# A change to a kernel

A Trainium2 kernel in raw Bass. Each change is traced through the code before it is run; then its result is given, and at the end why.

## The inputs

The reference program's inputs, by name, type and shape:

~~~text
x: float32 [4, 512, 128]
ctx_1024: float32 [4, 32, 128]
L0_xattn_Wq: float32 [128, 128]
L0_xattn_Wk: float32 [128, 128]
L0_xattn_Wv: float32 [128, 128]
L0_xattn_gru_wih: float32 [384, 128]
L0_xattn_gru_whh: float32 [384, 128]
L0_xattn_gru_bih: float32 [384]
L0_xattn_gru_bhh: float32 [384]
L0_xattn_slot_norm_w: float32 [128]
L0_xattn_input_norm_w: float32 [128]
L0_ffn_Wg: float32 [128, 8]
L0_ffn_W1: float32 [8, 128, 512]
L0_ffn_W2: float32 [8, 512, 128]
~~~

## The kernel

This version passes the check below. Parts that the changes do not touch are left out, as marked.

~~~python
import concourse.bass as bass
from concourse import mybir
from contextlib import ExitStack
def slot_attention_and_switch_ffn(
    nc: bass.Bass,
    x: bass.AP,
    ctx_in: bass.AP,
    Wq: bass.AP,
    Wk: bass.AP,
    Wv: bass.AP,
    wih: bass.AP,
    whh: bass.AP,
    bih: bass.AP,
    bhh: bass.AP,
    slot_w: bass.AP,
    input_w: bass.AP,
    Wg: bass.AP,
    W1: bass.AP,
    W2: bass.AP,
    out: bass.AP,
):
    f32 = mybir.dt.float32
    f32r = mybir.dt.float32r
    bf16 = mybir.dt.bfloat16
    ALU = mybir.AluOpType
    ACT = mybir.ActivationFunctionType
    AX = mybir.AxisListType.X
    P = 128
    B, N, D = x.shape
    M = ctx_in.shape[1]
    G3 = wih.shape[0]
    E = Wg.shape[1]
    H = W1.shape[2]
    CAP = N // E
    NG = 2
    BG = B // NG
    C = N // P
    CG = BG * C
    J = H // P
    NP = E // 2
    KG = BG * M
    NH = N // 2
    HS = [(hf, i) for hf in range(2) for i in range(BG)]
    SQ = 32
    NB = NH // SQ
    ITERS = 3
    HALVES = ITERS * NG
    EPS_RMS = 1e-6
    EPS_ATT = 1e-6
    EPS_LN = 1e-5
    SCALE = float(D) ** -0.5
    STEPS = NG * NP
    DROPPED = 1024.0
    ctx = ExitStack()
    with ctx:
        def sb(name, shape, dt=f32):
            return ctx.enter_context(nc.sbuf_tensor(name, shape, dt))
        def sem(name):
            return ctx.enter_context(nc.semaphore(name))
        def sems(name, n):
            return [sem(f"{name}{i}") for i in range(n)]
        x_tok = sb("x_tok", [P, B * C, D])
        xn_tok = sb("xn_tok", [P, B * C, D])
        xT = sb("xT", [P, B, N])
        h = sb("h", [P, B, N])
        h2 = sb("h2", [P, B, N])
        Wq_t = sb("Wq_t", [P, D])
        bias_rows = sb("bias_rows", [6, D])
# ... lines 69 to 79 left out
        VW = [sb(f"VW{g}", [P, G3]) for g in range(NG)]
        W1_t = sb("W1_t", [P, E, H])
        W2_t = sb("W2_t", [P, E, J, D])
        ident = sb("ident", [P, P])
        ident_r = sb("ident_r", [P, P], f32r)
        center = sb("center", [P, P])
# ... lines 86 to 101 left out
        rho = [sb(f"rho{g}", [P, NB]) for g in range(NG)]
        rhoT = [sb(f"rhoT{g}", [P, NH]) for g in range(NG)]
        sc = [sb(f"sc{g}", [P, NH]) for g in range(NG)]
        smax = [sb(f"smax{g}", [P, 1]) for g in range(NG)]
        nmax = [sb(f"nmax{g}", [P, 1]) for g in range(NG)]
# ... lines 107 to 111 left out
        deni = [sb(f"deni{g}", [P, NB]) for g in range(NG)]
        attn = [sb(f"attn{g}", [P, NH]) for g in range(NG)]
        msT = attn
        r_b = sb("r_b", [P, B, N])
# ... lines 116 to 126 left out
        lsum = sb("lsum", [P, B * C])
        gate = sb("gate", [P, B * C])
        first = sb("first", [P, B * C, E])
        fmax = sb("fmax", [P, B * C])
# ... lines 131 to 144 left out
        y_rows = nc.dram_tensor("y_rows", [BG * E * CAP, D], f32)
        y_hi = sb("y_hi", [P, 2, B, D], f32r)
        y_lo = sb("y_lo", [P, 2, B, D], f32r)
        x2_tok = xn_tok
        xln = x_tok
        srow = q_b
        hid = [a[:, 0:BG, :].rearrange("p b n -> p (b n)").rearrange("p (e j s) -> p e j s", e=2, j=J)
               for a in (r_b, z_b)]
        xe = h2[:, :, :].rearrange("p b n -> p (b n)").rearrange("p (e b c) -> p e b c", e=E, b=B)
        oT = d_b
        res = h
        ps = ctx.enter_context(nc.psum_tensor("ps", [P, 8, N], f32))
        bank = [ps[:, i, :] for i in range(8)]
        gate_bank = [ps[:, 2 * i:2 * i + 2, :] for i in range(BG)]
        RV = [a[:, :, 0:NH] for a in gate_bank]
        HV = [a[:, :, NH:N] for a in gate_bank]
        ZV = [ps[:, 2 * (BG + i):2 * (BG + i) + 2, 0:NH] for i in range(BG)]
        sc_ps, ms_ps = bank[4][:, NH:N], bank[5][:, NH:N]
        sum_ps, den_ps = bank[6][:, NH:NH + 1], bank[7][:, NH:N]
        acc_bank = [bank[4], bank[5]]
        back2_bank = [bank[4], bank[5], bank[0], bank[1]]
        choice_bank = [bank[6], bank[0]]
        row_bank = [bank[4], bank[5]]
        disp_bank = [bank[2], bank[3], bank[0], bank[1]]
        x_bank = [bank[6], bank[7]]
        norm_bank = [ps[:, 6, :], ps[:, 7, :], ps[:, 6, :], None]
        late_x_bank = [bank[1], bank[0]]
        vw_bank = [bank[2], bank[3]]
        hid_bank = [bank[2], bank[3]]
        y_bank = [bank[6], bank[7]]
        back_bank = [bank[0], bank[1], bank[2], bank[3]]
        x_in = sems("x_in", B)
        ctx_in_s, wkv_in, wq_in, wih_in, whh_in = (sem(n) for n in ("ctx_ld", "wkv_ld", "wq_ld", "wih_ld", "whh_ld"))
        norms_in, bias_in, wg_in = sem("norms_ld"), sem("bias_ld"), sem("wg_ld")
        w1_in, w2_in = sem("w1_ld"), sem("w2_ld")
        out_done = sem("out_done")
        ysb, y_put, idx, y_zero = (sem(n) for n in ("ysb", "y_put", "idx", "y_zero"))
        y_got = sems("y_got", BG)
        pool_set, dve_set, fold_set = (sem(n) for n in ("pool_set", "dve_set", "fold_set"))
        xstat, xmv, xrstd, xnorm, xnT, hinit, xTp, xTc = (
            sem(n) for n in ("xstat", "xmv", "xrstd", "xnorm", "xnT", "hinit", "xTp", "xTc"))
        cssq, crho, cnorm, wtr, wtr_c, kv_p, kv_c, m_p, m_c, vw_p, vw_c, hb_set = (
            sem(n) for n in ("cssq", "crho", "cnorm", "wtr", "wtr_c", "kv_p", "kv_c", "m_p", "m_c", "vw_p", "vw_c", "hb_set"))
        names = ["h_ready", "sq", "ms", "msT", "mse", "rho", "rhoT", "smax", "nmax", "exp", "einv",
                 "den", "denT", "denc", "deni", "rdT", "attn", "omax", "fmx", "fold",
                 "rh", "xn", "zp", "tr", "hn", "hb", "q", "tz", "zh", "n", "c"]
        S = [{k: sem(f"{k}_{'AB'[g]}") for k in names} for g in range(NG)]
        x2T, x2P, x2st, x2mv, x2rs, x2nm, x2ln, x2c, xhi, xlv = (
            sem(n) for n in ("x2T", "x2P", "x2st", "x2mv", "x2rs", "x2nm", "x2ln", "x2c", "xhi", "xlv"))
        lgP, lmx, dl, gl, lx, ls, gt, fi, fm, mk, posP, pl = (
            sem(n) for n in ("lgP", "lmx", "dl", "gl", "lx", "ls", "gt", "fi", "fm", "mk", "posP", "pl"))
        dsp, xeP, xeC, srP, srC, cmb, hidP, hidC, yP, yh, yl, accP, accD, oTs, oTv, backP, go, fin = (
            sem(n) for n in ("dsp", "xeP", "xeC", "srP", "srC", "cmb", "hidP", "hidC", "yP", "yh", "yl",
                             "accP", "accD", "oTs", "oTv", "backP", "go", "fin"))
        block = ctx.enter_context(nc.Block())
        def batch(g, i):
            return BG * g + i
        def halves(a):
            return a.rearrange("p (f n) -> p f n", f=2)
        @block.sync
        def _(sp):
            def load_x(b):
                sp.dma_start(x_tok[:, b * C:(b + 1) * C, :],
                             x[b].rearrange("(c p) d -> p c d", p=P)).then_inc(x_in[b], 16)
            load_x(0)
            load_x(1)
            sp.dma_start(Wq_t[:, :], Wq).then_inc(wq_in, 16)
            sp.dma_start(whh_t[:, :, :], whh.rearrange("(a p) d -> p a d", p=P)).then_inc(whh_in, 16)
            sp.dma_start(bias_rows[0:3, :], bih.rearrange("(a d) -> a d", d=D)).then_inc(bias_in, 16)
            sp.dma_start(bias_rows[3:6, :], bhh.rearrange("(a d) -> a d", d=D)).then_inc(bias_in, 16)
            sp.dma_start(Wg_t[:, :], Wg).then_inc(wg_in, 16)
            sp.dma_start(wih_t[:, :, :], wih.rearrange("(a p) d -> p a d", p=P)).then_inc(wih_in, 16)
            load_x(2)
            load_x(3)
            sp.wait_ge(wih_in, 16)
            sp.dma_start(W1_t[:, :, :], W1.rearrange("e d h -> d e h")).then_inc(w1_in, 16)
            sp.dma_start(W2_t[:, :, :, :], W2.rearrange("e (j p) d -> p e j d", p=P)).then_inc(w2_in, 16)
            for k in range(NP):
                sp.wait_ge(ysb, k + 1)
                sp.dma_start(y_rows.ap().rearrange("(i k p) d -> k p i d", i=BG, p=P)[k],
                             y_sb[:, k, :, :]).then_inc(y_put, 16)
            for b in range(B):
                sp.wait_ge(fin, (C, 2 * C, 3 * C, 3 * C + 1)[b])
                sp.dma_start(out[b].rearrange("(c p) d -> p c d", p=P),
                             res[:, b, :].rearrange("p (c d) -> p c d", d=D)).then_inc(out_done, 16)
            sp.wait_ge(out_done, 16 * B)
        @block.gpsimd
        def _(pool):
            nc.gpsimd.memset(ident[:, :], 0.0).then_inc(pool_set, 1)
            nc.gpsimd.memset(tri[:, :], 1.0).then_inc(pool_set, 1)
            pool.wait_ge(pool_set, 2)
            nc.gpsimd.affine_select(out=ident[:, :], in_=ident[:, :], compare_op=ALU.not_equal, fill=1.0,
                                    base=0, pattern=[[-1, P]], channel_multiplier=1).then_inc(pool_set, 1)
            nc.gpsimd.affine_select(out=tri[:, :], in_=tri[:, :], compare_op=ALU.is_gt, fill=0.0,
                                    base=0, pattern=[[1, P]], channel_multiplier=-1).then_inc(pool_set, 1)
            nc.gpsimd.iota(slot_iota[:, :], [[1, N]], base=0, channel_multiplier=0,
                           allow_small_or_imprecise_dtypes=True).then_inc(pool_set, 1)
            nc.gpsimd.iota(pair_iota[:, :], [[P, NP]], base=0, channel_multiplier=1,
                           allow_small_or_imprecise_dtypes=True).then_inc(pool_set, 1)
            nc.gpsimd.iota(rev[:, :, :], [[0, CG], [-1, E]], base=E, channel_multiplier=0,
                           allow_small_or_imprecise_dtypes=True).then_inc(pool_set, 1)
            pool.wait_ge(pool_set, 4)
            for k in range(2):
                nc.gpsimd.tensor_copy(fold[:, k * KG:(k + 1) * KG], ident[:, 0:KG]).then_inc(fold_set, 1)
            pool.wait_ge(fold_set, 2)
            for k in range(2):
                nc.gpsimd.tensor_tensor(fold[:, k * KG:(k + 1) * KG], fold[:, k * KG:(k + 1) * KG],
                                        ident[:, KG:P], ALU.add).then_inc(fold_set, 1)
            pool.wait_ge(dve_set, 3)
            pool.wait_ge(cssq, 1)
            nc.gpsimd.tensor_scalar(rho_c[:, :], ssq[:, :], 1.0 / D, EPS_RMS, ALU.mult, ALU.add).then_inc(crho, 1)
            pool.wait_ge(crho, 1)
            nc.gpsimd.tensor_tensor(rho_c[:, :], rho_c[:, :], mhalf[:, 0:1], ALU.pow).then_inc(crho, 1)
            def x_rstd(b):
                cs = slice(b * C, (b + 1) * C)
                pool.wait_ge(xmv, (b + 1) * C)
                nc.gpsimd.tensor_scalar(rstd[:, cs], mv[:, cs, 1], 1.0, EPS_LN, ALU.mult, ALU.add).then_inc(xrstd, 1)
                pool.wait_ge(xrstd, 2 * b + 1)
                nc.gpsimd.tensor_tensor(rstd[:, cs], rstd[:, cs], mhalf[:, 0:C], ALU.pow).then_inc(xrstd, 1)
            x_rstd(0)
            x_rstd(1)
            def rho_step(g, t):
                s = S[g]
                pool.wait_ge(s["msT"], t + 1)
                nc.gpsimd.tensor_scalar(mse[g][:, :], msT[g][:, :].rearrange("p (j q) -> p j q", q=SQ)[:, :, 0],
                                        1.0, EPS_RMS, ALU.mult, ALU.add).then_inc(s["mse"], 1)
                pool.wait_ge(s["mse"], t + 1)
                nc.gpsimd.tensor_tensor(rho[g][:, :], mse[g][:, :], mhalf[:, 0:NB], ALU.pow).then_inc(s["rho"], 1)
            def x2_rstd(b):
                cs = slice(b * C, (b + 1) * C)
                pool.wait_ge(x2mv, (b + 1) * C)
                nc.gpsimd.tensor_scalar(rstd[:, cs], mv[:, cs, 1], 1.0, EPS_LN, ALU.mult, ALU.add).then_inc(x2rs, 1)
                pool.wait_ge(x2rs, 2 * b + 1)
                nc.gpsimd.tensor_tensor(rstd[:, cs], rstd[:, cs], mhalf[:, 0:C], ALU.pow).then_inc(x2rs, 1)
# ... lines 279 to 287 left out
            def fetch_rows(b):
                for n in range(b * C, (b + 1) * C):
                    nc.gpsimd.indirect_dma_start(
                        out=y_tok[:, n, :], out_offset=None, in_=y_rows.ap(),
                        in_offset=bass.IndirectOffsetOnAxis(ap=row_of[:, n:n + 1], axis=0),
                        bounds_check=BG * E * CAP - 1, oob_is_err=False).then_inc(y_got[b], 16)
# ... lines 294 to 299 left out
        def _(act):
# ... lines 301 to 305 left out
            act.wait_ge(pool_set, 4)
            nc.scalar.activation(ident_r[:, :], ident[:, :], ACT.Copy)
            def x_out(b):
                act.wait_ge(xTp, b + 1)
                nc.scalar.activation(xT[:, b, :], (x_bank[b] if b < 2 else late_x_bank[b - 2])[:, :],
                                     ACT.Copy).then_inc(xTc, 1)
            x_out(0)
            x_out(1)
            act.wait_ge(wtr, 3)
            nc.scalar.activation(WkvT[:, :, :], bank[0][:, 0:2 * P].rearrange("p (a d) -> p a d", d=D),
                                 ACT.Copy).then_inc(wtr_c, 1)
            act.wait_ge(wtr, 4)
            nc.scalar.activation(whhT[:, 0:2 * D], bank[1][:, 0:2 * D], ACT.Copy, scale=0.5)
            nc.scalar.activation(whhT[:, 2 * D:G3], bank[1][:, 2 * D:G3], ACT.Copy, scale=0.25).then_inc(wtr_c, 1)
            nc.scalar.activation(cols[:, 0:6], bank[1][:, G3:G3 + 6], ACT.Copy).then_inc(wtr_c, 1)
            act.wait_ge(kv_p, 1)
            nc.scalar.activation(kvT[:, :, :], bank[0][:, 0:2 * B * M].rearrange("p (a m) -> p a m", a=2),
                                 ACT.Copy).then_inc(kv_c, 1)
            def square(g, i, t):
                s, b = S[g], batch(g, i)
                act.wait_ge(s["h_ready"], BG * t + i + 1)
                nc.scalar.activation(h2[:, b, :], h[:, b, :], ACT.Square, scale=0.5).then_inc(s["sq"], 1)
            def first_slots(b):
                act.wait_ge(xnT, b + 1)
                if b < 3:
                    nc.scalar.activation(h[:, b, :], norm_bank[b], ACT.Copy, scale=2.0).then_inc(S[b // BG]["h_ready"], 1)
                else:
                    nc.scalar.activation(halves(h[:, b, :]), ZV[0], ACT.Copy, scale=2.0).then_inc(S[b // BG]["h_ready"], 1)
            def vw_out(g):
                act.wait_ge(vw_p, g + 1)
                nc.scalar.activation(VW[g][:, :], vw_bank[g][:, 0:G3], ACT.Copy).then_inc(vw_c, 1)
            def wih_out():
                act.wait_ge(wtr, 5)
                nc.scalar.activation(wihT[:, :], bank[2][:, 0:G3], ACT.Copy).then_inc(wtr_c, 1)
            def exps(g, t):
                s = S[g]
                act.wait_ge(s["nmax"], t + 1)
                nc.scalar.activation(ex[g][:, :], sc[g][:, :], ACT.Exp, bias=nmax[g][:, 0:1],
                                     accum_out=esum[g][:, 0:1]).then_inc(s["exp"], 1)
            def reset(g, i, t):
                s, b, k = S[g], batch(g, i), BG * t + i + 1
                act.wait_ge(s["rh"], k)
                nc.scalar.activation(halves(r_b[:, b, :]), RV[i], ACT.Tanh, bias=half_b[:, 0:1],
                                     scale=0.5).then_inc(s["tr"], 1)
            def bias_n(g, i, t):
                s, k = S[g], BG * t + i + 1
                act.wait_ge(s["hn"], k)
                nc.scalar.activation(HV[i], HV[i], ACT.Identity, bias=half_b[:, 2:3]).then_inc(s["hb"], 1)
            def update(g, i, t):
                s, b, k = S[g], batch(g, i), BG * t + BG - i
                act.wait_ge(s["zp"], k)
                nc.scalar.activation(halves(z_b[:, b, :]), ZV[i], ACT.Tanh, bias=half_b[:, 1:2],
                                     scale=0.5).then_inc(s["tz"], 1)
            def candidate(g, i, t):
                s, b, k = S[g], batch(g, i), BG * t + i + 1
                act.wait_ge(s["xn"], k)
                nc.scalar.activation(halves(n_b[:, b, :]), HV[i], ACT.Tanh, bias=cols[:, 2:3]).then_inc(s["n"], 1)
            def x2_out(b):
                cs = slice(b * C, (b + 1) * C)
                act.wait_ge(x2P, b + 1)
                nc.scalar.activation(x2_tok[:, cs, :], back2_bank[b][:, :].rearrange("p (c d) -> p c d", d=D),
                                     ACT.Copy).then_inc(x2c, 1)
            def x2_norm(b):
                act.wait_ge(x2nm, b + 1)
                for c in range(b * C, (b + 1) * C):
                    nc.scalar.activation(xln[:, c, :], x2_tok[:, c, :], ACT.Identity, bias=nmr[:, c:c + 1],
                                         scale=rstd[:, c:c + 1]).then_inc(x2ln, 1)
            def x_high(b):
                cs = slice(b * C, (b + 1) * C)
                act.wait_ge(x2ln, (b + 1) * C)
                nc.scalar.activation(x_hi[:, cs, :], xln[:, cs, :], ACT.Copy).then_inc(xhi, 1)
            def gate_exp(g):
                cs = slice(g * CG, (g + 1) * CG)
                act.wait_ge(gl, g + 1)
                nc.scalar.activation(lex[:, cs, :], lg[:, cs, :], ACT.Exp).then_inc(lx, 1)
            def dispatched_out(b):
                act.wait_ge(xeP, b + 1)
                nc.scalar.activation(xe[:, :, b, :], disp_bank[b][:, :].rearrange("p (e c) -> p e c", c=CAP),
                                     ACT.Copy).then_inc(xeC, 1)
            def rows_out(b):
                act.wait_ge(srP, b - BG + 1)
                nc.scalar.activation(srow[:, b, :], row_bank[b % BG][:, :], ACT.Copy).then_inc(srC, 1)
            def gelu_table():
                act.wait_ge(dve_set, 3)
                nc.scalar.activation(gelu_one[:, :], mhalf[:, 0:1], ACT.Gelu_apprx_tanh)
# ... lines 391 to 439 left out
            def gelu(s):
                if s == 1:
                    act.wait_ge(x2T, B)
                if s >= 2:
                    act.wait_ge(yP, s - 1)
                for e in range(2):
                    act.wait_ge(hidP, 2 * s + e + 1)
                    nc.scalar.activation(hid[s % 2][:, e, :, :],
                                         hid_bank[e][:, :].rearrange("p (j s) -> p j s", j=J),
                                         ACT.Gelu_apprx_tanh).then_inc(hidC, 1)
            def y_out(s):
                act.wait_ge(yP, s + 1)
                nc.scalar.activation(y_sb[:, s, :, :],
                                     y_bank[s % 2][:, 0:BG * D].rearrange("p (b d) -> p b d", d=D),
                                     ACT.Copy).then_inc(ysb, 1)
            def y_high(s):
                act.wait_ge(yP, s + 1)
                if s >= NP + 2:
                    act.wait_ge(accP, s - NP - 1)
                nc.scalar.activation(y_hi[:, s % 2, 0:BG, :],
                                     y_bank[s % 2][:, 0:BG * D].rearrange("p (b d) -> p b d", d=D),
                                     ACT.Copy).then_inc(yh, 1)
            def summed_out(b):
                act.wait_ge(accD, b - BG + 1)
                nc.scalar.activation(oT[:, b, :], acc_bank[b % BG][:, :], ACT.Copy).then_inc(oTs, 1)
            x2_out(2)
            gelu(0)
            x2_out(3)
            gelu(1)
            y_out(0)
            x2_norm(2)
            gelu(2)
            x_high(2)
            x2_norm(3)
            x_high(3)
            y_out(1)
            gelu(3)
            y_out(2)
            y_out(3)
            dispatched_out(2)
            dispatched_out(3)
            rows_out(2)
            rows_out(3)
            gelu(4)
            for s in range(NP, STEPS):
                if s + 1 < STEPS:
                    gelu(s + 1)
                else:
                    gate_exp(1)
                y_high(s)
            summed_out(2)
            act.wait_ge(gt, 2)
            act.wait_ge(backP, B - BG)
            for c in range(C):
                n = (B - 1) * C + c
                nc.scalar.activation(oT[:, B - 1, c * P:(c + 1) * P], back_bank[B - 1][:, c * P:(c + 1) * P],
                                     ACT.Copy, scale=gate[:, n:n + 1]).then_inc(go, 1)
        @block.vector
        def _(dve):
            v = nc.vector
            v.memset(mean_w[:, :], 1.0 / D).then_inc(dve_set, 1)
            v.memset(ones_b[:, :], 1.0).then_inc(dve_set, 1)
            v.memset(mhalf[:, :], -0.5).then_inc(dve_set, 1)
            dve.wait_ge(pool_set, 4)
            v.tensor_scalar(center[:, :], ident[:, :], -1.0 / D, None, ALU.add).then_inc(dve_set, 1)
            dve.wait_ge(ctx_in_s, 16)
            v.tensor_tensor_reduce(out=ctx_sq[:, :], in0=ctx_t[:, :], in1=ctx_t[:, :], scale=1.0, scalar=0.0,
                                   op0=ALU.mult, op1=ALU.add, accum_out=ssq[:, 0:1]).then_inc(cssq, 1)
            def x_stats(b):
                dve.wait_ge(x_in[b], 16)
                for c in range(b * C, (b + 1) * C):
                    v.bn_stats(stats[:, c, :], x_tok[:, c, :]).then_inc(xstat, 1)
                for c in range(b * C, (b + 1) * C):
                    dve.wait_ge(xstat, c + 1)
                    v.bn_aggr(mv[:, c, :], stats[:, c, :]).then_inc(xmv, 1)
            def x_norm(b):
                dve.wait_ge(xrstd, 2 * b + 2)
                for c in range(b * C, (b + 1) * C):
                    v.tensor_scalar(xn_tok[:, c, :], x_tok[:, c, :], mv[:, c, 0:1], rstd[:, c:c + 1],
                                    ALU.subtract, ALU.mult).then_inc(xnorm, 1)
            x_stats(0)
# ... lines 521 to 533 left out
            def squares(g, t):
                dve.wait_ge(S[g]["ms"], t + 1)
                v.transpose(msT[g][:, :], ms_ps).then_inc(S[g]["msT"], 1)
            def spread_rho(g, t):
                s = S[g]
                dve.wait_ge(s["rho"], t + 1)
                v.transpose(rhoT[g][:, :].rearrange("p (j q) -> p j q", q=SQ),
                            rho[g][:, :].unsqueeze(2).broadcast_to([P, NB, SQ])).then_inc(s["rhoT"], 1)
            def scaled_scores(g, t):
                s = S[g]
                dve.wait_ge(s["rhoT"], t + 1)
                if g == 1:
                    dve.wait_ge(S[0]["tz"], BG * (t + 1))
                elif t > 0:
                    dve.wait_ge(S[1]["tz"], BG * t)
                v.tensor_tensor_reduce(out=sc[g][:, :], in0=sc_ps, in1=rhoT[g][:, :], scale=1.0,
                                       scalar=-3.0e38, op0=ALU.mult, op1=ALU.max,
                                       accum_out=smax[g][:, 0:1]).then_inc(s["smax"], 1)
            def maxima(g, t):
                s = S[g]
                dve.wait_ge(s["smax"], t + 1)
                v.tensor_scalar(omax[g][:, :], smax[g][KG:P, :], -1.0, None, ALU.mult).then_inc(s["omax"], 1)
                dve.wait_ge(s["omax"], t + 1)
                v.scalar_tensor_tensor(out=nmax[g][0:KG, :], in0=smax[g][0:KG, :], scalar=-1.0, in1=omax[g][:, :],
                                       op0=ALU.mult, op1=ALU.min).then_inc(s["fmx"], 1)
                dve.wait_ge(s["fmx"], t + 1)
                v.tensor_copy(nmax[g][KG:P, :], nmax[g][0:KG, :]).then_inc(s["nmax"], 1)
            def softmax_scale(g, t):
                s = S[g]
                dve.wait_ge(s["fold"], t + 1)
                v.reciprocal(einv[g][:, :], sum_ps).then_inc(s["einv"], 1)
            def inv_denominators(g, t):
                s = S[g]
                dve.wait_ge(s["den"], t + 1)
                v.transpose(msT[g][:, :], den_ps).then_inc(s["denT"], 1)
                dve.wait_ge(s["denT"], t + 1)
                v.tensor_scalar(denc[g][:, :], msT[g][:, :].rearrange("p (j q) -> p j q", q=SQ)[:, :, 0],
                                EPS_ATT, None, ALU.add).then_inc(s["denc"], 1)
                dve.wait_ge(s["denc"], t + 1)
                v.reciprocal(deni[g][:, :], denc[g][:, :]).then_inc(s["deni"], 1)
            def spread_inv(g, t):
                s = S[g]
                dve.wait_ge(s["deni"], t + 1)
                v.transpose(rhoT[g][:, :].rearrange("p (j q) -> p j q", q=SQ),
                            deni[g][:, :].unsqueeze(2).broadcast_to([P, NB, SQ])).then_inc(s["rdT"], 1)
            def attention(g, t):
                s = S[g]
                dve.wait_ge(s["rdT"], t + 1)
                v.scalar_tensor_tensor(out=attn[g][:, :], in0=ex[g][:, :], scalar=einv[g][:, 0:1],
                                       in1=rhoT[g][:, :], op0=ALU.mult, op1=ALU.mult).then_inc(s["attn"], 1)
            def reset_hn(g, i, t):
                s, b, k = S[g], batch(g, i), BG * t + i + 1
                dve.wait_ge(s["tr"], k)
                dve.wait_ge(s["hb"], k)
                v.scalar_tensor_tensor(out=HV[i], in0=halves(r_b[:, b, :]), scalar=1.0, in1=HV[i],
                                       op0=ALU.add, op1=ALU.mult).then_inc(s["q"], 1)
            def kept_slots(g, i, t):
                s, b, k = S[g], batch(g, i), BG * t + i + 1
                dve.wait_ge(s["tz"], BG * t + BG - i)
                v.scalar_tensor_tensor(out=d_b[:, b, :], in0=z_b[:, b, :], scalar=1.0, in1=h[:, b, :],
                                       op0=ALU.add, op1=ALU.mult).then_inc(s["zh"], 1)
            def weigh_n(g, i, t):
                s, b, k = S[g], batch(g, i), BG * t + i + 1
                dve.wait_ge(s["tz"], BG * t + BG - i)
                dve.wait_ge(s["n"], k)
                v.scalar_tensor_tensor(out=n_b[:, b, :], in0=z_b[:, b, :], scalar=-1.0, in1=n_b[:, b, :],
                                       op0=ALU.add, op1=ALU.mult).then_inc(s["c"], 1)
            def new_slots(g, i, t):
                s, b, k = S[g], batch(g, i), BG * t + i + 1
                dve.wait_ge(s["c"], k)
                dve.wait_ge(s["zh"], BG * t + BG - i)
                v.scalar_tensor_tensor(out=h[:, b, :], in0=d_b[:, b, :], scalar=0.5, in1=n_b[:, b, :],
                                       op0=ALU.mult, op1=ALU.subtract).then_inc(s["h_ready"], 1)
            def final_x(b):
                g, i = b // BG, b % BG
                dve.wait_ge(xTc, b + 1)
                dve.wait_ge(S[g]["h_ready"], BG * ITERS + i + 1)
                v.scalar_tensor_tensor(out=xT[:, b, :], in0=h[:, b, :], scalar=0.5, in1=xT[:, b, :],
                                       op0=ALU.mult, op1=ALU.add).then_inc(x2T, 1)
            def half_biases():
                dve.wait_ge(wtr_c, 3)
                v.tensor_tensor(half_b[:, 0:2], cols[:, 0:2], cols[:, 3:5], ALU.add).then_inc(hb_set, 1)
                dve.wait_ge(hb_set, 1)
                v.tensor_scalar(half_b[:, 0:2], half_b[:, 0:2], 0.5, None, ALU.mult).then_inc(hb_set, 1)
                v.tensor_scalar(half_b[:, 2:3], cols[:, 5:6], 0.5, None, ALU.mult).then_inc(hb_set, 1)
            def x2_stats(b):
                dve.wait_ge(x2c, b + 1)
                for c in range(b * C, (b + 1) * C):
                    v.bn_stats(stats[:, c, :], x2_tok[:, c, :]).then_inc(x2st, 1)
                for c in range(b * C, (b + 1) * C):
                    dve.wait_ge(x2st, c + 1)
                    v.bn_aggr(mv[:, c, :], stats[:, c, :]).then_inc(x2mv, 1)
            def x2_shift(b):
                cs = slice(b * C, (b + 1) * C)
                dve.wait_ge(x2rs, 2 * b + 2)
                v.scalar_tensor_tensor(out=nmr[:, cs], in0=mv[:, cs, 0], scalar=-1.0, in1=rstd[:, cs],
                                       op0=ALU.mult, op1=ALU.mult).then_inc(x2nm, 1)
            def x_low(b):
                cs = slice(b * C, (b + 1) * C)
                dve.wait_ge(xhi, b + 1)
                v.tensor_tensor(x_lo[:, cs, :], xln[:, cs, :], x_hi[:, cs, :].bitcast(f32),
                                ALU.subtract).then_inc(xlv, 1)
            def wide(a, cs):
                return a[:, cs].unsqueeze(2).broadcast_to([P, cs.stop - cs.start, E])
            def choices(g):
                return choice_bank[g][:, 0:CG * E].rearrange("p (c e) -> p c e", e=E)
# ... lines 640 to 652 left out
            def place(g):
# ... lines 654 to 660 left out
                v.scalar_tensor_tensor(out=slot0[:, cs], in0=fmax[:, cs], scalar=-float(CAP), in1=posr[:, cs],
                                       op0=ALU.mult, op1=ALU.add).then_inc(pl, 1)
                dve.wait_ge(pl, 6 * g + 4)
                v.scalar_tensor_tensor(out=slot[:, cs], in0=slot0[:, cs], scalar=float(CAP * E), in1=over[:, cs],
                                       op0=ALU.add, op1=ALU.add).then_inc(pl, 1)
                dve.wait_ge(pl, 6 * g + 5)
                v.tensor_copy(slot_r[:, cs], slot[:, cs]).then_inc(pl, 1)
            def dispatch_hot(b):
                if b >= 2:
                    dve.wait_ge(xeP, b - 1)
                for c in range(C):
                    v.tensor_scalar(disp[:, b % 2, c, :], slot_iota[:, :], slot[:, b * C + c:b * C + c + 1], None,
                                    ALU.is_equal).then_inc(dsp, 1)
            def scale_logits(g):
                cs = slice(g * CG, (g + 1) * CG)
                dve.wait_ge(x2rs, 2 * BG * (g + 1))
                v.tensor_tensor(lg[:, cs, :], lg[:, cs, :], wide(rstd, cs), ALU.mult).then_inc(gl, 1)
            def gates(g):
                cs = slice(g * CG, (g + 1) * CG)
                dve.wait_ge(lx, g + 1)
                v.reduce_sum(lsum[:, cs], lex[:, cs, :], AX).then_inc(ls, 1)
                dve.wait_ge(ls, g + 1)
                v.reciprocal(gate[:, cs], lsum[:, cs]).then_inc(gt, 1)
            half_biases()
            x_stats(2)
# ... lines 686 to 742 left out
            def combine_hot(s):
                g, k = divmod(s, NP)
                if k >= 2:
                    dve.wait_ge(accP, k - 1)
                for b in range(BG * g, BG * (g + 1)):
                    dve.wait_ge(srC, b - BG + 1)
                    v.tensor_scalar(comb[s % 2][:, b, :], srow[:, b, :], pair_iota[:, k:k + 1], None,
                                    ALU.is_equal).then_inc(cmb, 1)
            def y_low(s):
                dve.wait_ge(yh, s - NP + 1)
                if s >= NP + 2:
                    dve.wait_ge(accP, s - NP - 1)
                v.tensor_tensor(y_lo[:, s % 2, 0:BG, :],
                                y_bank[s % 2][:, 0:BG * D].rearrange("p (b d) -> p b d", d=D),
                                y_hi[:, s % 2, 0:BG, :].bitcast(f32), ALU.subtract).then_inc(yl, 1)
            def source_rows(i):
                cs = slice(i * C, (i + 1) * C)
                dve.wait_ge(pl, 5)
                v.tensor_scalar(row_of[:, cs], slot[:, cs], float(i * E * CAP), None, ALU.add).then_inc(idx, 1)
            def gated_rows(b):
                dve.wait_ge(y_got[b], 16 * C)
                for n in range(b * C, (b + 1) * C):
                    c = n - b * C
                    v.scalar_tensor_tensor(out=res[:, b, c * D:(c + 1) * D], in0=y_tok[:, n, :],
                                           scalar=gate[:, n:n + 1], in1=x2_tok[:, n, :],
                                           op0=ALU.mult, op1=ALU.add).then_inc(fin, 1)
            def gated_out(b):
                dve.wait_ge(backP, b - BG + 1)
                for c in range(C):
                    n = b * C + c
                    v.scalar_tensor_tensor(out=res[:, b, c * D:(c + 1) * D], in0=back_bank[b][:, c * D:(c + 1) * D],
                                           scalar=gate[:, n:n + 1], in1=x2_tok[:, n, :],
                                           op0=ALU.mult, op1=ALU.add).then_inc(fin, 1)
            source_rows(0)
            source_rows(1)
            x2_stats(2)
            x2_stats(3)
            choose(1)
            x2_shift(2)
            x2_shift(3)
            place(1)
            dispatch_hot(2)
            x_low(2)
            dispatch_hot(3)
            x_low(3)
            scale_logits(1)
            combine_hot(4)
            combine_hot(5)
            y_low(4)
            y_low(5)
            combine_hot(6)
            dve.wait_ge(gt, 1)
            gated_rows(0)
            y_low(6)
            combine_hot(7)
            gated_rows(1)
            y_low(7)
            gates(1)
            dve.wait_ge(accD, BG)
            v.tensor_copy(oT[:, B - 1, :], acc_bank[BG - 1][:, :]).then_inc(oTv, 1)
            dve.wait_ge(gt, 2)
            gated_out(B - 2)
            dve.wait_ge(go, C)
            v.tensor_tensor(res[:, B - 1, :], oT[:, B - 1, :],
                            x2_tok[:, (B - 1) * C:B * C, :].rearrange("p c d -> p (c d)"), ALU.add).then_inc(fin, 1)
        @block.tensor
        def _(pe):
            mm = nc.tensor.matmul
            tr = nc.tensor.transpose
            def keep_clock(n, to=2):
                for _ in range(n):
                    mm(bank[to][:, 0:N], ones_b[:, :], ones_b[:, 0:1].broadcast_to([P, N]), start=True, stop=True)
            pe.wait_ge(dve_set, 2)
            keep_clock(7)
            pe.wait_ge(pool_set, 4)
            def x_T(b):
                pe.wait_ge(x_in[b], 16)
                if b == 2:
                    pe.wait_ge(S[1]["n"], BG * ITERS)
                to = x_bank[b] if b < 2 else late_x_bank[b - 2]
                for c in range(C):
                    last = tr(to[:, c * P:(c + 1) * P], x_tok[:, b * C + c, :], ident[:, :])
                last.then_inc(xTp, 1)
            def norm_T(b):
                if b < 2:
                    pe.wait_ge(xTc, b + 1)
                if b == 2:
                    pe.wait_ge(S[0]["h_ready"], 1)
                if b == 3:
                    pe.wait_ge(S[0]["smax"], 1)
                pe.wait_ge(xnorm, (b + 1) * C)
                for c in range(C):
                    to = norm_bank[b][:, c * P:(c + 1) * P] if b < 3 else ZV[0][:, c // 2, c % 2 * P:(c % 2 + 1) * P]
                    last = tr(to, xn_tok[:, b * C + c, :], ident[:, :])
                last.then_inc(xnT, 1)
            x_T(0)
            keep_clock(1)
            pe.wait_ge(norms_in, 32)
            tr(bank[1][:, 0:2], norm_rows[:, :], ident[0:2, 0:2]).then_inc(wtr, 1)
            pe.wait_ge(cnorm, 1)
            tr(bank[3][:, 0:P], ctx_n[:, :], ident[:, :]).then_inc(wtr, 1)
            x_T(1)
            keep_clock(1)
            pe.wait_ge(wkv_in, 32)
            tr(bank[0][:, 0:P], Wk_t[:, :], ident[:, :])
            tr(bank[0][:, P:2 * P], Wv_t[:, :], ident[:, :]).then_inc(wtr, 1)
            pe.wait_ge(m_c, 1)
            pe.wait_ge(whh_in, 16)
            pe.wait_ge(bias_in, 32)
            for a in range(3):
                tr(bank[1][:, a * P:(a + 1) * P], whh_t[:, a, :], ident[:, :])
            tr(bank[1][:, G3:G3 + 6], bias_rows[:, :], ident[0:6, 0:6]).then_inc(wtr, 1)
            keep_clock(1)
            pe.wait_ge(m_c, 2)
# ... lines 857 to 860 left out
            for a in range(3):
                last = tr(bank[2][:, a * P:(a + 1) * P], wih_t[:, a, :], ident[:, :])
            last.then_inc(wtr, 1)
            pe.wait_ge(wq_in, 16)
# ... lines 865 to 870 left out
            def v_wih(g):
                if g == 0:
                    pe.wait_ge(wtr_c, 4)
                if g == 1:
                    pe.wait_ge(m_c, 4)
                for hf, i in HS:
                    b, p = batch(g, i), hf * KG + i * M
                    last = mm(vw_bank[g][p:p + M, 0:G3], kvT[:, 1, b * M:(b + 1) * M], wihT[:, :],
                              start=True, stop=True)
                last.then_inc(vw_p, 1)
            def scores(g, t):
                s = S[g]
                pe.wait_ge(s["h_ready"], BG * (t + 1))
                if t == 0 and g == 1:
                    pe.wait_ge(S[0]["smax"], 1)
                for hf, i in HS:
                    b, p = batch(g, i), hf * KG + i * M
                    mm(sc_ps[p:p + M, :], Msc[:, b * M:(b + 1) * M], h[:, b, hf * NH:(hf + 1) * NH],
                       start=True, stop=True)
            def mean_squares(g, t):
                s = S[g]
                pe.wait_ge(s["sq"], BG * (t + 1))
                if t == 0 and g == 1:
                    pe.wait_ge(S[0]["msT"], 1)
                for hf, i in HS:
                    b, p = batch(g, i), hf * KG + i * M
                    last = mm(ms_ps[p:p + M, :], mean_w[:, :], h2[:, b, hf * NH:(hf + 1) * NH],
                              start=True, stop=True)
                last.then_inc(s["ms"], 1)
            def exp_sums(g, t):
                s = S[g]
                pe.wait_ge(s["exp"], t + 1)
                if t == 0 and g == 0:
                    pe.wait_ge(S[1]["h_ready"], 1)
                mm(sum_ps, fold[:, :], esum[g][:, 0:1], start=False, stop=True,
                   skip_group_check=True).then_inc(s["fold"], 1)
            def denominators(g, t):
                s = S[g]
                pe.wait_ge(s["einv"], t + 1)
                for k in range(P // M):
                    rows = slice(k * M, (k + 1) * M)
                    last = mm(den_ps[rows, :], einv[g][rows, 0:1].broadcast_to([M, M]), ex[g][rows, :],
                              start=False, stop=True, skip_group_check=True)
                last.then_inc(s["den"], 1)
            def gate_free(g, i, t):
                if g == 1:
                    pe.wait_ge(S[0]["n"], BG * t + i + 1)
                elif t > 0:
                    pe.wait_ge(S[1]["n"], BG * (t - 1) + i + 1)
            def slots_r(g, i, t):
                s, b = S[g], batch(g, i)
                gate_free(g, i, t)
                pe.wait_ge(s["h_ready"], BG * t + i + 1)
                for hf in range(2):
                    mm(RV[i][:, hf, :], whhT[:, 0:P], h[:, b, hf * NH:(hf + 1) * NH], start=True, stop=False,
                       skip_group_check=True)
            def slots_n(g, i, t):
                s, b = S[g], batch(g, i)
                for hf in range(2):
                    last = mm(HV[i][:, hf, :], whhT[:, 2 * P:3 * P], h[:, b, hf * NH:(hf + 1) * NH], start=False,
                              stop=False, skip_group_check=True)
                last.then_inc(s["hn"], 1)
            def slots_z(g, i, t, parts=(0, 1)):
# ... lines 934 to 945 left out
                for hf in parts:
                    mm(ZV[i][:, hf, :], whhT[:, P:2 * P], h[:, b, hf * NH:(hf + 1) * NH], start=True, stop=False,
                       skip_group_check=True)
            def attn_gate(g, i, gate, to):
                b = batch(g, i)
                for hf in range(2):
                    p = hf * KG + i * M
                    last = mm(to[:, hf, :], VW[g][p:p + M, gate * P:(gate + 1) * P], attn[g][p:p + M, :],
                              start=False, stop=True, skip_group_check=True)
                return last
            def attn_r(g, t):
                pe.wait_ge(S[g]["attn"], t + 1)
                pe.wait_ge(S[g]["hb"], BG * (t + 1))
                for i in range(BG):
                    attn_gate(g, i, 0, RV[i]).then_inc(S[g]["rh"], 1)
            def attn_z(g, t):
                for i in reversed(range(BG)):
                    attn_gate(g, i, 1, ZV[i]).then_inc(S[g]["zp"], 1)
            def attn_n(g, t):
                pe.wait_ge(S[g]["q"], BG * (t + 1))
                for i in range(BG):
                    attn_gate(g, i, 2, HV[i]).then_inc(S[g]["xn"], 1)
            def x2_back(b):
                if b < 2:
                    pe.wait_ge(S[1]["tz"], BG * ITERS)
                pe.wait_ge(x2T, b + 1)
                for c in range(C):
                    last = tr(back2_bank[b][:, c * P:(c + 1) * P], xT[:, b, c * P:(c + 1) * P], ident[:, :])
                last.then_inc(x2P, 1)
            def logits(b):
                g, i = divmod(b, BG)
                if g == 0:
                    pe.wait_ge(S[1]["tz"], BG * ITERS)
                else:
                    pe.wait_ge(x2c, BG + 1)
                for c in range(C):
                    last = mm(choice_bank[g][:, (i * C + c) * E:(i * C + c + 1) * E], xT[:, b, c * P:(c + 1) * P],
                              Wg_c[:, :], start=True, stop=True)
                last.then_inc(lgP, 1)
            def positions(g):
                pe.wait_ge(mk, g + 1)
                to = choice_bank[g][:, 0:CG * E].rearrange("p (b c) -> p b c", b=BG)
                of = mask[:, g * CG:(g + 1) * CG, :].rearrange("p (b c) e -> p b (c e)", b=BG)
                for k in range(1, C):
                    mm(to[:, :, k * E:C * E], ones_b[:, :], of[:, :, 0:(C - k) * E], start=(k == 1),
                       stop=False, skip_group_check=True)
                mm(to, tri[:, :], of, start=False, stop=True, skip_group_check=True).then_inc(posP, 1)
            def slot_rows(b):
                g = b // BG
                pe.wait_ge(pl, 6 * g + 6)
                pe.wait_ge(x2c, BG)
                for c in range(C):
                    last = mm(row_bank[b % BG][:, c * P:(c + 1) * P],
                              slot_r[:, b * C + c:b * C + c + 1].broadcast_to([P, P]),
                              ident_r[:, :], start=True, stop=True)
                last.then_inc(srP, 1)
            def dispatch(b):
                if b < BG:
# ... lines 1004 to 1006 left out
                for part in (x_hi, x_lo):
                    pe.wait_ge(xhi if part is x_hi else xlv, b + 1)
                    for c in range(C):
                        if part is x_hi:
                            pe.wait_ge(dsp, b * C + c + 1)
                        last = mm(disp_bank[b][:, :], part[:, b * C + c, :], disp[:, b % 2, c, :],
                                  start=(c == 0 and part is x_hi), stop=(c == C - 1 and part is x_lo))
                last.then_inc(xeP, 1)
            norm_T(1)
            v_wih(0)
# ... lines 1017 to 1061 left out
            x_T(3)
            keep_clock(2, to=7)
            positions(0)
            keep_clock(12, to=7)
            dispatch(0)
            dispatch(1)
            def up(s):
                g, k = divmod(s, NP)
                for e in range(2):
                    ex_ = 2 * k + e
                    n = 2 * s + e
                    if n >= 2:
                        pe.wait_ge(hidC, n - 1)
                    rhs = xe[:, ex_, BG * g:BG * (g + 1), :].rearrange("p b c -> p (b c)")
                    for j in range(J):
                        last = mm(hid_bank[e][:, j * BG * CAP:(j + 1) * BG * CAP],
                                  W1_t[:, ex_, j * P:(j + 1) * P], rhs, start=True, stop=True)
                    last.then_inc(hidP, 1)
            def down(s):
                k = s % NP
                pe.wait_ge(hidC, 2 * (s + 1))
                if s >= NP + 2:
                    pe.wait_ge(yl, s - NP - 1)
                elif s >= 2:
                    pe.wait_ge(ysb, s - 1)
                for i in range(BG):
                    for j in range(J):
                        for e in range(2):
                            last = mm(y_bank[s % 2][e * CAP:(e + 1) * CAP, i * D:(i + 1) * D],
                                      hid[s % 2][:, e, j, i * CAP:(i + 1) * CAP], W2_t[:, 2 * k + e, j, :],
                                      start=(j == 0), stop=(j == J - 1))
                last.then_inc(yP, 1)
            def combine(s):
                g, k = divmod(s, NP)
                pe.wait_ge(yl, k + 1)
                for i in range(BG):
                    pe.wait_ge(cmb, BG * k + i + 1)
                    for part in (y_hi, y_lo):
                        last = mm(acc_bank[i][:, :], part[:, s % 2, i, :], comb[s % 2][:, BG * g + i, :],
                                  start=(k == 0 and part is y_hi), stop=(k == NP - 1 and part is y_lo))
                    if k == NP - 1:
                        last.then_inc(accD, 1)
                    elif i == BG - 1:
                        last.then_inc(accP, 1)
            def back(b):
                if b == B - 1:
                    pe.wait_ge(oTv, 1)
                else:
                    pe.wait_ge(oTs, b - BG + 1)
                for c in range(C):
                    last = tr(back_bank[b][:, c * P:(c + 1) * P], oT[:, b, c * P:(c + 1) * P], ident[:, :])
                last.then_inc(backP, 1)
            pe.wait_ge(w1_in, 16)
            pe.wait_ge(w2_in, 16)
            x2_back(2)
            pe.wait_ge(xeC, BG)
            up(0)
            x2_back(3)
            up(1)
            logits(2)
            logits(3)
            down(0)
            positions(1)
            up(2)
            down(1)
            up(3)
            down(2)
            down(3)
            dispatch(2)
            dispatch(3)
            slot_rows(2)
            slot_rows(3)
            pe.wait_ge(xeC, B)
            up(4)
            up(5)
            down(4)
# ... lines 1138 to 1148 left out
_INS = ["x", "ctx_1024", "L0_xattn_Wq", "L0_xattn_Wk", "L0_xattn_Wv", "L0_xattn_gru_wih", "L0_xattn_gru_whh",
        "L0_xattn_gru_bih", "L0_xattn_gru_bhh", "L0_xattn_slot_norm_w", "L0_xattn_input_norm_w",
        "L0_ffn_Wg", "L0_ffn_W1", "L0_ffn_W2"]
def kernel(**inputs):
# ... lines 1153 to 1158 left out
    for name in _INS:
        a = _np.ascontiguousarray(inputs[name])
        arrays[f"in_{name}_dram"] = a
        args.append(nc.dram_tensor(f"in_{name}_dram", a.shape, _mybir.dt.from_np(a.dtype), kind="ExternalInput").ap())
    shape = tuple(inputs["x"].shape)
    args.append(nc.dram_tensor("out_0_dram", shape, _mybir.dt.float32, kind="ExternalOutput").ap())
# ... lines 1165 to 1168 left out
~~~

## The check

Each version is built for the chip and then run in the instruction-level simulator with its race detector on. The run must end, and the outputs must be finite and agree with the reference within bounds. A version can fail by a data race, a semaphore race, a deadlock, NaN or inf, wrong values, a read of memory that it has not written, or a refusal by the build. The simulator fills memory that was never written with NaN and refuses most reads of bytes that still belong to an earlier tile. The race detector takes semaphore waits and drains, with what follows from them, as order. Queue order serves between TensorE's matmuls and transposes, except in the row-tile case below; on another engine it does not order a compute instruction's write after an earlier compute instruction's read, whatever the distance. It also counts as data races, when nothing orders them, two engines on one PSUM bank and 32-partition quadrant, reads included; two matmuls from different row tiles of one tiling mode into one bank and quadrant; and two Pool instructions in which different Q7 cores both read or both write the same 16 partitions, the cores being counted from each operand's start partition. A wait on an engine's compute instruction covers its earlier compute instructions. Most reads of SBUF or PSUM bytes last written under another tensor's name are refused, padding included.

## Change 1, to the kernel above

~~~diff
--- before.py
+++ after.py
@@ -41,6 +41,7 @@
     KG = BG * M
     NH = N // 2
     HS = [(hf, i) for hf in range(2) for i in range(BG)]
+    SLOT_HALF = [slice(0, NH), slice(NH, N)]
     SQ = 32
     NB = NH // SQ
     ITERS = 3
@@ -172,7 +173,7 @@
         vw_bank = [bank[2], bank[3]]
         hid_bank = [bank[2], bank[3]]
         y_bank = [bank[6], bank[7]]
-        back_bank = [bank[0], bank[1], bank[2], bank[3]]
+        back_bank = [[bank[2], bank[3]], [bank[0], bank[1]]]
         x_in = sems("x_in", B)
         ctx_in_s, wkv_in, wq_in, wih_in, whh_in = (sem(n) for n in ("ctx_ld", "wkv_ld", "wq_ld", "wih_ld", "whh_ld"))
         norms_in, bias_in, wg_in = sem("norms_ld"), sem("bias_ld"), sem("wg_ld")
@@ -193,9 +194,9 @@
             sem(n) for n in ("x2T", "x2P", "x2st", "x2mv", "x2rs", "x2nm", "x2ln", "x2c", "xhi", "xlv"))
         lgP, lmx, dl, gl, lx, ls, gt, fi, fm, mk, posP, pl = (
             sem(n) for n in ("lgP", "lmx", "dl", "gl", "lx", "ls", "gt", "fi", "fm", "mk", "posP", "pl"))
-        dsp, xeP, xeC, srP, srC, cmb, hidP, hidC, yP, yh, yl, accP, accD, oTs, oTv, backP, go, fin = (
+        dsp, xeP, xeC, srP, srC, cmb, hidP, hidC, yP, yh, yl, accP, accD, oTs, backP, fin = (
             sem(n) for n in ("dsp", "xeP", "xeC", "srP", "srC", "cmb", "hidP", "hidC", "yP", "yh", "yl",
-                             "accP", "accD", "oTs", "oTv", "backP", "go", "fin"))
+                             "accP", "accD", "oTs", "backP", "fin"))
         block = ctx.enter_context(nc.Block())
         def batch(g, i):
             return BG * g + i
@@ -223,11 +224,16 @@
                 sp.wait_ge(ysb, k + 1)
                 sp.dma_start(y_rows.ap().rearrange("(i k p) d -> k p i d", i=BG, p=P)[k],
                              y_sb[:, k, :, :]).then_inc(y_put, 16)
-            for b in range(B):
-                sp.wait_ge(fin, (C, 2 * C, 3 * C, 3 * C + 1)[b])
+            for b in range(B - 1):
+                sp.wait_ge(fin, C * (b + 1))
                 sp.dma_start(out[b].rearrange("(c p) d -> p c d", p=P),
                              res[:, b, :].rearrange("p (c d) -> p c d", d=D)).then_inc(out_done, 16)
-            sp.wait_ge(out_done, 16 * B)
+            for k in range(2):
+                cs = slice(2 * k, 2 * k + 2)
+                sp.wait_ge(fin, C * (B - 1) + 2 * k + 2)
+                sp.dma_start(out[B - 1].rearrange("(c p) d -> p c d", p=P)[:, cs, :],
+                             res[:, B - 1, :].rearrange("p (c d) -> p c d", d=D)[:, cs, :]).then_inc(out_done, 16)
+            sp.wait_ge(out_done, 16 * (B + 1))
         @block.gpsimd
         def _(pool):
             nc.gpsimd.memset(ident[:, :], 0.0).then_inc(pool_set, 1)
@@ -461,7 +467,8 @@
                                      ACT.Copy).then_inc(yh, 1)
             def summed_out(b):
                 act.wait_ge(accD, b - BG + 1)
-                nc.scalar.activation(oT[:, b, :], acc_bank[b % BG][:, :], ACT.Copy).then_inc(oTs, 1)
+                for cs in SLOT_HALF:
+                    nc.scalar.activation(oT[:, b, cs], acc_bank[b % BG][:, cs], ACT.Copy).then_inc(oTs, 1)
             x2_out(2)
             gelu(0)
             x2_out(3)
@@ -488,12 +495,7 @@
                     gate_exp(1)
                 y_high(s)
             summed_out(2)
-            act.wait_ge(gt, 2)
-            act.wait_ge(backP, B - BG)
-            for c in range(C):
-                n = (B - 1) * C + c
-                nc.scalar.activation(oT[:, B - 1, c * P:(c + 1) * P], back_bank[B - 1][:, c * P:(c + 1) * P],
-                                     ACT.Copy, scale=gate[:, n:n + 1]).then_inc(go, 1)
+            summed_out(3)
         @block.vector
         def _(dve):
             v = nc.vector
@@ -767,10 +769,10 @@
                                            scalar=gate[:, n:n + 1], in1=x2_tok[:, n, :],
                                            op0=ALU.mult, op1=ALU.add).then_inc(fin, 1)
             def gated_out(b):
-                dve.wait_ge(backP, b - BG + 1)
                 for c in range(C):
                     n = b * C + c
-                    v.scalar_tensor_tensor(out=res[:, b, c * D:(c + 1) * D], in0=back_bank[b][:, c * D:(c + 1) * D],
+                    dve.wait_ge(backP, 2 * ((n - BG * C) // 2) + 2)
+                    v.scalar_tensor_tensor(out=res[:, b, c * D:(c + 1) * D], in0=back_bank[b - BG][c // 2][:, c % 2 * D:(c % 2 + 1) * D],
                                            scalar=gate[:, n:n + 1], in1=x2_tok[:, n, :],
                                            op0=ALU.mult, op1=ALU.add).then_inc(fin, 1)
             source_rows(0)
@@ -798,13 +800,9 @@
             gated_rows(1)
             y_low(7)
             gates(1)
-            dve.wait_ge(accD, BG)
-            v.tensor_copy(oT[:, B - 1, :], acc_bank[BG - 1][:, :]).then_inc(oTv, 1)
             dve.wait_ge(gt, 2)
-            gated_out(B - 2)
-            dve.wait_ge(go, C)
-            v.tensor_tensor(res[:, B - 1, :], oT[:, B - 1, :],
-                            x2_tok[:, (B - 1) * C:B * C, :].rearrange("p c d -> p (c d)"), ALU.add).then_inc(fin, 1)
+            gated_out(2)
+            gated_out(3)
         @block.tensor
         def _(pe):
             mm = nc.tensor.matmul
@@ -1104,13 +1102,10 @@
                     elif i == BG - 1:
                         last.then_inc(accP, 1)
             def back(b):
-                if b == B - 1:
-                    pe.wait_ge(oTv, 1)
-                else:
-                    pe.wait_ge(oTs, b - BG + 1)
                 for c in range(C):
-                    last = tr(back_bank[b][:, c * P:(c + 1) * P], oT[:, b, c * P:(c + 1) * P], ident[:, :])
-                last.then_inc(backP, 1)
+                    pe.wait_ge(oTs, 2 * (b - BG) + c // 2 + 1)
+                    to = back_bank[b - BG][c // 2][:, c % 2 * P:(c % 2 + 1) * P]
+                    tr(to, oT[:, b, c * P:(c + 1) * P], ident[:, :]).then_inc(backP, 1)
             pe.wait_ge(w1_in, 16)
             pe.wait_ge(w2_in, 16)
             x2_back(2)
~~~

### Trace

1. Hunks in order.
   - Constant `SLOT_HALF`: column ranges 0:NH and NH:N.
   - `back_bank`: from four banks indexed by b to two pairs, [2,3] for batch 2 and [0,1] for batch 3.
   - Semaphores `oTv` and `go` are removed.
   - SP: output DMAs for b = 0..2 at `C * (b + 1)`, then two half DMAs for batch 3; the final wait is `16 * (B + 1)`.
   - ACT `summed_out`: two copies per batch, two `oTs` increments; the tail calls `summed_out(3)` instead of the scaled copies.
   - DVE `gated_out`: a `backP` wait per slice and new bank indexing; the tail drops the `oT` copy and the final add, and calls `gated_out(3)`.
   - PE `back`: an `oTs` wait and a `backP` increment per transpose.

2. Sizes. `bank` slices are [128, N] float32 of one PSUM bank, and 512 floats fill 2 KiB, so N = 512, C = 4, NH = 256. The printed B-indexed lists and the calls `combine_hot(4)` to `combine_hot(7)` give B = 4, BG = 2, NP = 4, STEPS = 8. D = P = 128. `SLOT_HALF` is 0:256 and 256:512, and it is defined after `NH`.

3. `oTs` counts. ACT runs `summed_out(2)`: `act.wait_ge(accD, 1)`, copy columns 0:256 (oTs 1), copy 256:512 (oTs 2). `summed_out(3)` waits accD 2 and gives oTs 3 and 4. PE waits `2 * (b - BG) + c // 2 + 1`: batch 2 gives 1, 1, 2, 2 and batch 3 gives 3, 3, 4, 4. Transposes c = 0, 1 read columns 0:256 and c = 2, 3 read 256:512. Each count matches the half that holds its bytes.

4. Does `accD` 2 really mean bank 5 is finished? `combine(7)` has k = 3 = NP-1, so i = 0 increments after bank 4 and i = 1 after bank 5, with the increment on the last matmul of each. ACT reads bank 4 while PE still writes bank 5, a different bank. The removed DVE copy leaves ACT as the only reader of bank 5.

5. ACT now writes `oT[:, 3, :]`, which is `d_b[:, 3, :]`. Earlier DVE wrote and read these bytes in `kept_slots` and `new_slots`. Does anything order ACT after those reads? `summed_out(3)` waits accD, which PE increments after `combine` waited `yl` and `cmb`, both incremented by DVE instructions far later in its queue. A wait covers earlier instructions on that engine, so the write is ordered. The tensor is the same, so no foreign name is involved.

6. `backP` counts. PE increments once per transpose, 1..8. DVE waits `2 * ((n - 8) // 2) + 2`: n = 8, 9 → 2; n = 10, 11 → 4; n = 12, 13 → 6; n = 14, 15 → 8. Batch 2 slices c = 0, 1 are in bank 2 and c = 2, 3 in bank 3; batch 3 uses banks 0 and 1 likewise. When DVE starts on bank 2 both writes there are complete, and PE goes on in bank 3. The same holds for each later bank: no bank is written again by a printed line. PE/DVE collision through an early half closes here.

7. Are banks 2 and 3 free when `back(2)` begins? They are `hid_bank`, last read by ACT's `gelu(7)`. `back(2)` first waits oTs 1, from ACT's `summed_out(2)`, which follows gelu(7) in the ACT queue. `down(7)` also waits `hidC` 16. Bank 3 is newly touched by batch 2, and the same waits cover it.

8. Are banks 0 and 1 free for `back(3)`? Bank 0 was `choice_bank[1]` (DVE) and `disp_bank[2]` (ACT); bank 1 was `disp_bank[3]`. PE waits `xeC` B = 4 before `up(4)`, after both `dispatched_out` calls. DVE's choice reads in `place(1)` precede `combine_hot(7)`, whose `cmb` increment PE waits for. No reader remains. Banks 6 and 7, with late `y_low` reads, are not used. The tail calls of `combine` and `back`, and any `keep_clock` among them, are in the left-out lines 1138 to 1148, so nothing is concluded from them.

9. Two transposes share a bank at disjoint 128-column ranges. The Trainium skill's PSUM page states that packed transposes in one bank are fine because nothing accumulates; clearing bits leaves data. Each output is fp32, 128 × 128, inside one bank.

10. `fin` counts. `gated_rows(0)` gives 4, `gated_rows(1)` 8, `gated_out(2)` 12, `gated_out(3)` 16. SP waits 4, 8, 12, then 12 + 2 = 14 for c = 0:2 and 16 for c = 2:4. At 14 DVE may still write c = 2, 3 of `res[:, 3, :]`, columns 256:512, while the DMA reads 0:256: disjoint bytes. DRAM and SBUF slices have the same [128, 2, 128] shape, and the two cover batch 3 once.

11. `out_done`: 3 + 2 = 5 DMAs, 80 in all, and the wait is 16 × 5 = 80. The Trainium skill's DMA page warns that a shared semaphore is ambiguous at intermediate values; only the full total is waited for here.

12. Removed waits. ACT's `gt` wait guarded only its own `gate` scale, which is gone. DVE keeps `dve.wait_ge(gt, 2)` before `gated_out(2)`, so the `gate[:, 8:16]` reads come after `gates(1)`'s reciprocal. `x2_tok` of batch 3 was written by ACT before `x2_stats(3)` waited x2c 4. The write to `res` = `h` of batch 3 follows PE and ACT reads through `backP`, since PE's late work depends on both queues.

13. Operands. `scalar_tensor_tensor` has one PSUM input, `back_bank`, and SBUF `x2_tok`, all fp32 [128, 128]. ACT copies PSUM to SBUF. Values: res = transposed sum × gate + x2, the same for both batches and equal to the old scale-then-add.

14. Can the tail wait in a circle? DVE waits PE (`backP`), PE waits ACT (`oTs`), ACT waits PE's `combine(7)`, which needs `yl` and `cmb` of step 7, issued by DVE before `gated_out`. `gates(1)` needs `lx` 2, given by `gate_exp(1)` after `scale_logits(1)`, earlier in DVE's queue. The chain ends.

15. Weighing. No fault was found. The riskiest new access is DVE reading bank 2 while PE goes on with `back(2)`; `dve.wait_ge(backP, 2 * ((n - BG * C) // 2) + 2)` together with the split banks closes it. The remaining doubt is the unseen PE tail. The forecast is a pass.

Verdict before the run: it passes the check (chance of passing: 92 in 100).

### Result

The version passed the check. It also gave the right result on a Trainium2 chip.

## Why change 1 passed

A near version failed with a data race:

~~~text
PsumBankConflict: PSUM bank conflict (core 0): DVE READ(ps) and the earlier PE WRITE(ps) both use PSUM bank 2, partitions 0-31, and nothing orders them: the earlier instruction is PE instruction #593 and engine DVE is only synchronized with PE instructions through #590.
Prior Instruction I-1867 :  PE Matmult wait:S[oTs]>=2 out=[dt.float32@ps_set+1408:[[4096, 128], [1, 128]]] in=[dt.float32@ident_set:[[128, 128], [1, 128]], dt.float32@d_b_set+1408:[[2048, 128], [1, 128]]] start_tensor_calc=True stop_tensor_calc=True is_transpose=True tile_size=(128, 128) tile_position=(0, 0)  update:S[backP]++1
[cut]
~~~

From that version to this one:

~~~diff
--- before.py
+++ after.py
@@ -174,5 +174,5 @@
         hid_bank = [bank[2], bank[3]]
         y_bank = [bank[6], bank[7]]
-        back_bank = [bank[0], bank[1], bank[2], bank[3]]
+        back_bank = [[bank[2], bank[3]], [bank[0], bank[1]]]
         x_in = sems("x_in", B)
         ctx_in_s, wkv_in, wq_in, wih_in, whh_in = (sem(n) for n in ("ctx_ld", "wkv_ld", "wq_ld", "wih_ld", "whh_ld"))
@@ -772,6 +772,6 @@
                 for c in range(C):
                     n = b * C + c
-                    dve.wait_ge(backP, n - BG * C + 1)
-                    v.scalar_tensor_tensor(out=res[:, b, c * D:(c + 1) * D], in0=back_bank[b][:, c * D:(c + 1) * D],
+                    dve.wait_ge(backP, 2 * ((n - BG * C) // 2) + 2)
+                    v.scalar_tensor_tensor(out=res[:, b, c * D:(c + 1) * D], in0=back_bank[b - BG][c // 2][:, c % 2 * D:(c % 2 + 1) * D],
                                            scalar=gate[:, n:n + 1], in1=x2_tok[:, n, :],
                                            op0=ALU.mult, op1=ALU.add).then_inc(fin, 1)
@@ -1105,5 +1105,5 @@
                 for c in range(C):
                     pe.wait_ge(oTs, 2 * (b - BG) + c // 2 + 1)
-                    to = back_bank[b][:, c * P:(c + 1) * P]
+                    to = back_bank[b - BG][c // 2][:, c % 2 * P:(c % 2 + 1) * P]
                     tr(to, oT[:, b, c * P:(c + 1) * P], ident[:, :]).then_inc(backP, 1)
             pe.wait_ge(w1_in, 16)
~~~

Finishing each batch in pieces puts DVE in `gated_out` while PE is still issuing transposes of the same batch.

The near version kept one bank per batch, `back_bank[b]`, and waited `backP, n - BG * C + 1`. For n = 8 that wait is 1. DVE could then read columns 0:128 of bank 2 while PE still had c = 1, 2, 3 to write there.

The message shows this. `ps_set+1408` is 2 × 512 + 384, so the PE write is c = 3 of batch 2 in bank 2. DVE is synchronized only through #590, while the write is #593. The DVE instruction is not printed; likely it is the n = 8 read.

Disjoint columns do not help. The Trainium skill's PSUM page says two engines collide per bank and quadrant, and the message applies the same rule.

In this version `back_bank[b - BG][c // 2]` gives each pair of transposes its own bank. `2 * ((n - BG * C) // 2) + 2` waits for 2, 4, 6 and 8. A bank is read only after both its writes, while PE moves on to another. Both edits are needed.

In the kernel before the change, one `backP` increment per batch gave that protection, with `dve.wait_ge(backP, b - BG + 1)` for batch 2 and ACT's `act.wait_ge(backP, B - BG)` for batch 3.

The trace in hindsight. Step 6 decided it: waits of 2, 4, 6 and 8 pair with banks 2, 3, 0 and 1, so both writes to a bank are complete before DVE reads it. Step 15 named the same pair of lines.

Steps 3 and 10 recount correctly: `oTs` 1, 1, 2, 2, 3, 3, 4, 4, and `fin` 4, 8, 12, 14, 16.

Step 8 left open the PE tail in the left-out lines. The simulator pass settles that doubt for the race detector, and the separate chip run gave the right result.

To carry over. When a wait on a whole batch of PSUM writes is split into waits on pieces, check that each piece a reader takes early has its own bank and that the count covers every write to that bank; disjoint columns are not enough.
